# A change to a kernel

A Trainium2 kernel in raw Bass. Each change is traced through the code before it is run; then its result is given, and at the end why.

## The inputs

From the reference program:

~~~python
kernel_name = 'mk_conv_seq_d4_conv_nhwc256_ffa9a0'
~~~

The reference program's inputs, by name, type and shape:

~~~text
x: float32 [2, 64, 64, 256]
L0_conv_Wq: float32 [256, 256]
L0_conv_Wk: float32 [256, 256]
L0_conv_Wv1: float32 [256, 256]
L0_conv_Wv2: float32 [256, 256]
L0_conv_Wo: float32 [256, 256]
L0_conv_ln_agg_g: float32 [256]
L0_conv_ln_agg_b: float32 [256]
L0_conv_W1: float32 [256, 512]
L0_conv_b1: float32 [512]
L0_conv_W2: float32 [512, 256]
L0_conv_b2: float32 [256]
L0_conv_ln_out_g: float32 [256]
L0_conv_ln_out_b: float32 [256]
L1_conv_ln_gamma: float32 [256]
L1_conv_ln_beta: float32 [256]
L1_conv_w_q: float32 [256, 256]
L1_conv_b_q: float32 [256]
L1_conv_w_k: float32 [256, 256]
L1_conv_b_k: float32 [256]
L1_conv_w_v: float32 [256, 256]
L1_conv_b_v: float32 [256]
L1_conv_w_p: float32 [256, 256]
L1_conv_b_p: float32 [256]
L2_conv_Wq: float32 [256, 256]
L2_conv_Wk: float32 [256, 256]
L2_conv_Wv1: float32 [256, 256]
L2_conv_Wv2: float32 [256, 256]
L2_conv_Wo: float32 [256, 256]
L2_conv_ln_agg_g: float32 [256]
L2_conv_ln_agg_b: float32 [256]
L2_conv_W1: float32 [256, 512]
L2_conv_b1: float32 [512]
L2_conv_W2: float32 [512, 256]
L2_conv_b2: float32 [256]
L2_conv_ln_out_g: float32 [256]
L2_conv_ln_out_b: float32 [256]
L3_conv_kernel: float32 [3, 3, 256]
~~~

## The kernel

This version passes the check below. Parts that the changes do not touch are left out, as marked.

~~~python
from contextlib import ExitStack
import numpy as np
import concourse.bass as bass
from concourse import mybir
F32 = mybir.dt.float32
F32R = mybir.dt.float32r
ALU = mybir.AluOpType
ACT = mybir.ActivationFunctionType
AX_X = mybir.AxisListType.X
AX_XY = mybir.AxisListType.XY
P = 128
B, N, E, H = 2, 64, 256, 8
D = E // H
KC = E // P
F = 2 * E
FC = F // P
R = P // D
BANK = 512
PAIRS = N // 2
GROUPS = N // 4
# ... lines 21 to 23 left out
CH = E // 2
# ... lines 25 to 27 left out
TOK = N * N
KT = TOK // P
CHUNK = TOK // BANK
class Step:
    def __init__(self, half, odd, per=2):
        self.half, self.odd, self.per = half, odd, per
    def __add__(self, k):
        return Step(self.half, self.odd + k, self.per)
    def __sub__(self, k):
        return self + -k
    @property
    def slot(self):
        return self.odd % 2
    @property
    def pair(self):
        return self.half + self.odd // 2
    @property
    def number(self):
        return self.half * self.per + self.odd
CREDIT = 96
def after(step, per=1, nth=None):
    return step.number * per + (per if nth is None else nth) + CREDIT
def slot_after(step, dmas=1):
    return (step.pair + 1) * (16 * dmas) + CREDIT
def quarter(sems, n):
    return list(sems)[n::4]
def credit_share(eng, sems, n):
    for sem in quarter(sems, n):
        eng.sem_inc(sem, CREDIT)
def clear_share(eng, sems, n):
    for sem in quarter(sems, n):
        eng.sem_clear(sem)
# ... lines 60 to 84 left out
        @block.sync
        def _(sp):
            clear_share(sp, sems, 3)
def settle(eng, sem):
    eng.sem_inc(sem, 1)
def high_part(lib, to, of):
# ... lines 91 to 98 stand in the diff
        eye = consts["eye"][:, :]
        wv1, wo = sb("wv1", [P, KC, E]), sb("wo", [P, KC, E])
        w1, w2 = sb("w1", [P, KC, F]), sb("w2", [P, FC, E])
        agg_g, agg_b, b1 = sb("agg_g", [P, KC]), sb("agg_b", [P, KC]), sb("b1", [P, FC])
        out_g, out_b, b2 = sb("out_g", [P, E]), sb("out_b", [P, E]), sb("b2", [P, KC])
        v2 = sb("v2", [P, CH, N])
        scores = sb("scores", [P, R * N, N])
        scores_i = scores[:, :, :].rearrange("p (r i) l -> p r i l", r=R)
        neg_max = sb("neg_max", [P, R * N])[:, :]
        neg_max_i = neg_max.rearrange("p (r i) -> p r i", r=R)
        work = sb("work", [P, 15744])
        at = [0]
        def part(n):
            at[0] += n
            assert at[0] <= 15744
# ... lines 114 to 124 stand in the diff
        prod_d = [part(CU * N) for _ in range(2)]
        prod_p = [part(CU * N) for _ in range(2)]
        a_sb = [part(HPOOL * N) for _ in range(2)]
        probs = part(2 * R * N)
        x_pair, x_res, x_pairT, hn, hT, on = (part(E) for _ in range(6))
        o_sb = part(REGIONS * P).rearrange("p (k n) -> p k n", k=REGIONS)
        reluT = part(F)
        small = sb("small", [P, 80])
        sums = [small[:, 16 + 8 * k:24 + 8 * k] for k in range(2)]
        inv = small[:, 40:48]
        stats1, stats2 = small[:, 48:54], small[:, 54:60]
        root, near, rstd, shift = (small[:, 60 + 2 * k:62 + 2 * k] for k in range(4))
        eps = small[:, 70:71]
        x_toks = x.rearrange("b (s i) j c -> b s (i j) c", i=2)
        x_cols = x.rearrange("b r (s j) c -> b s j r c", j=2)
# ... lines 140 to 147 stand in the diff
                 "probs_ready", "a_mm", "a_copy", "d_ready", "p_ready", "unit_mm",
                 "o_copy", "wo_mm", "h0_ready", "stats1", "mean1", "stats2",
                 "mean2", "root", "rstd", "hn_ready", "hT_mm", "hT_copy", "w1_mm",
                 "relu_ready", "w2_mm", "on_ready", "scaled", "out_ready", "out_stored",
                 "settled", "sp_settled")
        s = {k: sem(k) for k in names}
        with nc.Block() as block:
# ... lines 155 to 159 left out
                credit_share(act, s.values(), 1)
            @block.sync
            def _(sp):
                credit_share(sp, s.values(), 2)
            @block.vector
            def _(dve):
# ... lines 166 to 181 stand in the diff
                s_psum = psum[:, 4:8, 0:E]
                @block.sync
                def _(sp):
                    def load(g, i):
                        sp.wait_ge(s["xT_mm"], after(g - 2))
                        for t in range(2):
                            sp.dma_start(x_row[g.slot][:, t, :],
                                         x_toks[bass.ds(b, 1), bass.ds(i * 2 + t, 1)].rearrange("a s p c -> p (a s c)")
                                         ).then_inc(rows_in[g.slot], 16)
                            for j in range(2):
                                sp.dma_start(x_col[g.slot][N * j:N * j + N, t, :],
                                             x_cols[bass.ds(b, 1), bass.ds(i * 2 + t, 1), j].rearrange("a s r c -> r (a s c)")
                                             ).then_inc(cols_in[g.slot], 16)
                    def load_weights(sp):
                        for dst, src in ((wv1, w["Wv1"]), (w1, w["W1"]), (w2, w["W2"])):
                            sp.dma_start(dst[:, :, :], src.rearrange("(k p) n -> p k n", p=P)).then_inc(weights_in, 16)
                        wo_rows = w["Wo"].rearrange("(k h q g) n -> g h q k n", k=REGIONS, h=2, g=4)
                        for g in range(4):
                            for h in range(2):
                                rows = slice(32 * g + 16 * h, 32 * g + 16 * h + 16)
                                sp.dma_start(wo[rows, :, :], wo_rows[g, h]).then_inc(weights_in, 16)
                        for dst, src in ((agg_g, w["ln_agg_g"]), (agg_b, w["ln_agg_b"]), (b1, w["b1"]), (b2, w["b2"])):
                            sp.dma_start(dst[:, :], src.rearrange("(k p) -> p k", p=P), allow_slow_non_contiguous=True).then_inc(weights_in, 16)
                        for dst, src in ((out_g, w["ln_out_g"]), (out_b, w["ln_out_b"])):
                            sp.dma_start(dst[:, :], src.rearrange("(a n) -> a n", a=1).to_broadcast([P, E])).then_inc(weights_in, 16)
                    half = b * (GROUPS // 2)
                    load(Step(half, 0), 0)
                    for dst, src in ((wq, w["Wq"]), (wk, w["Wk"]), (wv2, w["Wv2"])):
                        sp.dma_start(dst, src.rearrange("(k p) n -> p k n", p=P)).then_inc(s["qkv_in"], 16)
                    load(Step(half, 1), 1)
                    load_weights(sp)
                    with sp.Fori(0, GROUPS // 2 - 1) as i:
                        for u in range(2):
                            load(Step(half + i, 2 + u), i * 2 + 2 + u)
                    sp.wait_ge(weights_in, (b + 1) * (16 * WEIGHTS))
# ... lines 217 to 261 stand in the diff
                                        rows = slice(D * r, D * r + D)
                                        mm = nc.tensor.matmul(s_psum[N * t:N * t + N, r, l * N:l * N + N],
                                                              kT[g.slot][rows, t, l * N:l * N + N],
                                                              qT[g.slot][rows, t, l * N:l * N + N],
                                                              start=True, stop=True, tile_position=(D * r, N * t))
                            mm.then_inc(s["scores_mm"], 1)
# ... lines 268 to 315 stand in the diff
                                                  ).then_inc(s["q_copy"], 1)
                    def max_over_l(g, i, u):
                        dve.wait_ge(s["scores_copy"], after(g))
                        dve.wait_ge(s["maxima"], after_maxima(g - 1))
                        nc.vector.tensor_reduce(group_max, scores[:, :, bass.ds((i * 2 + u) * 4, 4)], AX_X, ALU.max
                                                ).then_inc(s["group_max"], 1)
                        dve.wait_ge(s["group_max"], after(g))
                        nc.vector.tensor_tensor(neg_max, neg_max, group_max, ALU.max).then_inc(s["maxima"], 1)
# ... lines 324 to 330 stand in the diff
                    nc.vector.tensor_scalar(neg_max, neg_max, -1.0 / float(np.sqrt(D)), None, ALU.mult
                                            ).then_inc(s["maxima"], 1)
            UNITS = "DDDPDPDPDPDDPDPD"
            NU = len(UNITS)
            ORDINAL = {e: [u for u, what in enumerate(UNITS) if what == e] for e in "DP"}
            ND, NPL = len(ORDINAL["D"]), len(ORDINAL["P"])
# ... lines 337 to 339 left out
            HEADS = [(0, 0), (0, 1), (0, 2), (1, 0), (1, 1), (1, 2), (1, 3), (0, 3)]
            SIDE = [CHANNELS[e][ORDINAL[e].index(u)][0] for u, e in enumerate(UNITS)]
            LAST_FIRST_ROW = max(u for u in range(NU) if SIDE[u] == 0)
            FIRST_SECOND_ROW = min(u for u in range(NU) if SIDE[u] == 1)
            A, OW, T, V, Y, X, Z = (0, 1), 2, 3, 4, 5, 6, 7
# ... lines 345 to 352 left out
            def pair_steps(eng, body):
                half = b * HALF
                def straight(n):
                    body(Step(half, n), n + 1 < PAIRS, 0 <= n < PAIRS, 0 <= n - 1 < PAIRS,
                         0 <= n - 2, n)
                for n in range(-1, 2):
                    straight(n)
                with eng.Fori(0, HALF - 2) as i:
                    for u in range(2):
                        body(Step(half + i, 2 + u), True, True, True, True, i * 2 + 2 + u)
                for n in range(PAIRS - 2, PAIRS + 2):
                    straight(n)
            def single_steps(eng, body):
                first = b * PAIRS
                def straight(n):
                    body(Step(first, n, 1), n + 1 < PAIRS, 0 <= n < PAIRS, 0 <= n - 1 < PAIRS,
                         0 <= n - 2, n)
                for n in range(-1, 2):
                    straight(n)
                with eng.Fori(2, PAIRS - 2) as n:
                    body(Step(first + n, 0, 1), True, True, True, True, n)
                for n in range(PAIRS - 2, PAIRS + 2):
                    straight(n)
            def after_root(n, nth=5, per=5):
                return (n.number + b - 1) * per + nth + CREDIT
# ... lines 378 to 384 left out
            with nc.Block() as block:
                @block.sync
                def _(sp):
                    def load_pair(m, i):
                        sp.wait_ge(s["pairT_mm"], after(m - 1))
                        sp.dma_start(x_pair, x_toks[bass.ds(b, 1), bass.ds(i, 1)].rearrange("a s p c -> p (a s c)")
                                     ).then_inc(s["pair_in"], 16)
                    def load_res(m, i):
                        sp.wait_ge(s["h0_ready"], after(m - 1))
                        sp.dma_start(x_res, x_toks[bass.ds(b, 1), bass.ds(i, 1)].rearrange("a s p c -> p (a s c)")
                                     ).then_inc(s["res_in"], 16)
                    def store(m, i):
                        sp.wait_ge(s["out_ready"], after(m))
                        sp.dma_start(out_toks[bass.ds(b, 1), bass.ds(i, 1)].rearrange("a s p c -> p (a s c)"),
# ... lines 399 to 417 left out
                def _(pe):
                    def unit(n, u):
                        if UNITS[u] == "D":
                            k = ORDINAL["D"].index(u)
                            pe.wait_ge(s["d_ready"], after(n, ND, k + 1))
                            src = prod_d[k % 2]
                        else:
                            k = ORDINAL["P"].index(u)
                            pe.wait_ge(s["p_ready"], after(n, NPL, k + 1))
                            src = prod_p[k % 2]
# ... lines 428 to 432 left out
                        row, first = channels_of(u)
                        for at_ in range(CU):
                            c = first + at_
                            to, g = ((c // 64) * 2 + row) * N, c % 4
# ... lines 437 to 442 left out
                    def body(n, prep, units, dense, last, i):
# ... lines 444 to 479 left out
                        if prep:
                            pe.wait_ge(s["probs_ready"], after(nxt))
                            a_bank = psum[:, T, :].rearrange("p (h j) -> p h j", j=N)
                            for row in range(2):
                                for lo in range(2):
                                    at_, other = HEADS.index((row, lo)), HEADS.index((row, 2 + lo))
# ... lines 486 to 520 left out
                def _(act):
                    def body(n, prep, units, dense, last, i):
# ... lines 523 to 546 left out
                        if prep:
                            act.wait_ge(s["pairT_mm"], after(nxt))
                            act.wait_ge(s["v1_mm"], after(nxt - 1))
                            nc.scalar.activation(x_pairT, psum[:, V, 0:E], ACT.Copy).then_inc(s["pairT_copy"], 1)
# ... lines 551 to 574 left out
                        if prep:
                            act.wait_ge(s["v1_mm"], after(nxt))
                            act.wait_ge(s["v1_diag_zero"], b + 1 + CREDIT)
                            act.wait_ge(s["unit_mm"], after(nxt - 1, NU, LAST_FIRST_ROW + 1))
                            put_v1(0).then_inc(s["v1_low"], 1)
                        if units:
                            act.wait_ge(s["unit_mm"], after(n, NU))
                            act.wait_ge(s["wo_mm"], after(n - 1))
                            nc.scalar.activation(o_sb, psum[:, OW, 0:E].rearrange("p (k n) -> p k n", k=REGIONS),
                                                 ACT.Copy).then_inc(s["o_copy"], 1)
# ... lines 585 to 587 left out
                    def put_v1(row):
                        of = psum[N * row:N * row + N, V, E:2 * E].rearrange("p (k h q g) -> p h k q g", h=2, q=16, g=4)
                        for h in range(2):
                            first = v1_diag[N * h:N * h + N, CH * 32 * row + 16 * h:]
                            to = bass.AP(first.tensor, first.offset,
# ... lines 593 to 597 left out
                def _(dve):
# ... lines 599 to 607 left out
                    def body(n, prep, units, dense, last, i):
                        nxt, prv, old = n + 1, n - 1, n - 2
                        if isinstance(i, int) and i == -1:
                            nc.vector.memset(psum[:, X, E:E + 8], 1.0).then_inc(s["small_set"], 1)
                            nc.vector.memset(eps, EPS_TRI).then_inc(s["small_set"], 1)
                            dve.wait_ge(s["small_set"], b * 2 + 2 + CREDIT)
# ... lines 614 to 667 left out
                    nc.vector.tensor_tensor(b1[:, :], b1[:, :], psum[:, Z, 0:FC], ALU.subtract).then_inc(b1_made, 1)
# ... lines 669 to 683 left out
                    def body(n, prep, units, dense, last, i):
                        old = n - 2
                        if isinstance(i, int) and i == -1:
                            nc.gpsimd.memset(v1_diag, 0.0).then_inc(s["v1_diag_zero"], 1)
                        if units:
                            for u in range(0, 6):
                                unit(n, u)
                        if last:
                            pool.wait_ge(s["on_ready"], after(old))
                            nc.gpsimd.tensor_tensor(on, on, out_g[:, :], ALU.mult).then_inc(s["scaled"], 1)
                            pool.wait_ge(s["scaled"], after(old))
                            nc.gpsimd.tensor_tensor(on, on, out_b[:, :], ALU.add
                                                    ).then_inc(s["out_ready"], 1)
                    pair_steps(pool, body)
        clear(nc, [weights_in, b1_mm, b1_made, b_made, *s.values()])
def global_layer(nc, consts, x, w, xn_dram, q_dram, out):
# ... lines 700 to 703 left out
    with ExitStack() as ctx:
        def sb(what, shape, dtype=F32):
            return ctx.enter_context(nc.sbuf_tensor(f"global_{what}", shape, dtype))
        def sem(what):
            return ctx.enter_context(nc.semaphore(f"global_{what}"))
        psum = ctx.enter_context(nc.psum_tensor("global_psum", [P, 8, BANK], F32))
# ... lines 710 to 712 left out
        gamma, beta, bp, wt = (sb(k, [P, E]) for k in ("gamma", "beta", "bp", "wt"))
# ... lines 714 to 721 left out
        def part(n):
            at[0] += n
            assert at[0] <= 10816
            return work[:, at[0] - n:at[0]]
# ... lines 726 to 731 left out
        wq, wk, wv, wp = (part(KC * E).rearrange("p (k n) -> p k n", k=KC) for _ in range(4))
# ... lines 733 to 735 left out
        rows = [part(TOK) for _ in range(2)]
# ... lines 737 to 760 left out
        with nc.Block() as block:
            WEIGHTS = 10
            @block.sync
            def _(sp):
                for dst, src in ((wq, w["w_q"]), (wk, w["w_k"]), (wv, w["w_v"]), (wp, w["w_p"])):
                    sp.dma_start(dst, src.rearrange("(k p) n -> p k n", p=P)).then_inc(weights_in, 16)
                for dst, src in ((bq, w["b_q"]), (bk, w["b_k"]), (bv, w["b_v"])):
                    sp.dma_start(dst[:, :], src.rearrange("(k p) -> p k", p=P), allow_slow_non_contiguous=True).then_inc(weights_in, 16)
                for dst, src in ((gamma, w["ln_gamma"]), (beta, w["ln_beta"]), (bp, w["b_p"])):
                    sp.dma_start(dst[:, :], src.rearrange("(a n) -> a n", a=1).to_broadcast([P, E])).then_inc(weights_in, 16)
# ... lines 771 to 800 left out
            def _(act):
# ... lines 802 to 804 left out
                nc.scalar.activation(wkT, psum[:, 1, :].rearrange("p (m c) -> p m c", m=KC), ACT.Copy).then_inc(wT_copy, 1)
                act.wait_ge(fold_mm, 1)
                nc.scalar.activation(wv_high[:, :, :], psum[:, 4, :].rearrange("p (k n) -> p k n", k=KC), ACT.Copy).then_inc(folded, 1)
                for k in range(KC):
                    nc.scalar.activation(bqk[:, k:k + 1], psum[:, 7, 8 + 8 * k:9 + 8 * k], ACT.Copy).then_inc(folded, 1)
                nc.scalar.activation(shift_const[:, :], psum[:, 7, 0:1], ACT.Copy, scale=1.0 / E).then_inc(folded, 1)
                nc.scalar.activation(wt[:, :], psum[:, 6, 0:E], ACT.Copy).then_inc(folded, 1)
            @block.vector
            def _(dve):
# ... lines 814 to 823 left out
                high_part(nc.vector, mq_high[:, :, :], mq_psum).then_inc(folded, 1)
                nc.vector.tensor_tensor(bp[:, :], bp[:, :], psum[:, 5, 0:E], ALU.add).then_inc(folded, 1)
                dve.wait_ge(folded, 7)
                nc.vector.tensor_tensor(mq_low[:, :, :], mq_psum, mq_high[:, :, :].bitcast(F32), ALU.subtract).then_inc(folded, 1)
                nc.vector.tensor_tensor(wv_low[:, :, :], wv_psum, wv_high[:, :, :].bitcast(F32), ALU.subtract).then_inc(folded, 1)
# ... lines 829 to 832 left out
        with nc.Fori(0, B) as b:
            def group_steps(eng, body):
                half = b * (G // 2)
                body(Step(half, -3), None, True, False, False)
                body(Step(half, -2), None, True, False, False)
                body(Step(half, -1), None, True, True, False)
                body(Step(half, 0), 0, True, True, True)
                with eng.Fori(0, G // 2 - 2) as i:
                    for u in range(2):
                        body(Step(half + i, 1 + u), i * 2 + 1 + u, True, True, True)
                for g in range(G - 3, G):
                    body(Step(half, g), g, False, g + 1 < G, True)
            with nc.Block() as block:
                @block.sync
                def _(sp):
# ... lines 848 to 855 left out
                    def store_q(g, i):
                        sp.wait_ge(s["q_copy"], after(g, KC))
# ... lines 858 to 874 left out
                    for g in (G - 2, G - 1):
                        sp.wait_ge(xn_stored[g % 2], slot_after(Step(half, g)))
                        settle(sp, s["sp_settled"])
                        sp.wait_ge(q_stored[g % 2], slot_after(Step(half, g), KC))
                    settle(sp, s["sp_settled"])
                XT, QB, VB = ((0, 1), (4, 5)), (2, 3), (6, 7)
                def xT_psum(g):
                    first, last = XT[g.slot]
                    return psum[:, first:last + 1, :]
                @block.vector
                def _(dve):
                    def moments(g):
                        dve.wait_ge(x_loaded[g.slot], slot_after(g))
# ... lines 888 to 909 left out
                    def body(g, i, norms, ahead, now):
                        if norms:
                            moments(g + 3)
                        if ahead:
                            keys = bass.ds((i + 1) * BANK, BANK) if i is not None else slice(0, BANK)
                            dve.wait_ge(s["k_high"], after(g + 1))
                            nc.vector.tensor_tensor(k_low[:, :, keys], xT_psum(g + 1), k_high[:, :, keys].bitcast(F32), ALU.subtract
                                                    ).then_inc(s["k_low"], 1)
                        if norms:
                            inverse(g + 3)
                        if now:
                            tiles = bass.ds(i * T4, T4)
                            dve.wait_ge(s["v_high"], after(g))
                            v_psum = psum[:, VB[0]:VB[1] + 1, :].rearrange("p a (t c) -> p (a t) c", c=E)
                            nc.vector.tensor_tensor(v_low[:, tiles, :], v_psum, v_high[:, tiles, :].bitcast(F32), ALU.subtract
                                                    ).then_inc(s["v_low"], 1)
                    group_steps(dve, body)
                @block.gpsimd
                def _(pool):
                    def body(g):
                        pool.wait_ge(s["centred"], after(g))
                        pool.wait_ge(xn_stored[(g - 2).slot], slot_after(g - 2))
                        pool.wait_ge(s["xT_mm"], after(g - 2))
                        nc.gpsimd.tensor_tensor(xn[g.slot], centred, gamma[:, :].unsqueeze(1).to_broadcast([P, T4, E]),
                                                ALU.mult).then_inc(s["scaled"], 1)
                        pool.wait_ge(s["scaled"], after(g))
                        nc.gpsimd.tensor_tensor(xn[g.slot], xn[g.slot], beta[:, :].unsqueeze(1).to_broadcast([P, T4, E]),
                                                ALU.add).then_inc(s["xn_ready"], 1)
# ... lines 938 to 944 left out
                def _(pe):
                    def body(g, i, norms, ahead, now):
                        if ahead:
                            pe.wait_ge(s["xn_ready"], after(g + 1))
                            pe.wait_ge(s["k_low"], after(g - 1))
                            for k in range(KC):
                                for t in range(T4):
                                    mm = nc.tensor.transpose(psum[:, XT[(g + 1).slot][k], t * P:t * P + P], xn[(g + 1).slot][:, t, k * P:k * P + P], eye)
                            mm.then_inc(s["xT_mm"], 1)
                        if now:
                            pe.wait_ge(s["k_low"], after(g))
                            pe.wait_ge(s["q_copy"], after(g - 1, KC))
                            keys = slice(i * BANK, (i + 1) * BANK)
                            for m in range(KC):
                                for k in range(KC):
                                    for at_, (m_part, x_part) in enumerate(((mq_high, k_high), (mq_high, k_low), (mq_low, k_high))):
                                        mm = nc.tensor.matmul(psum[:, QB[m], :], m_part[:, k, m * P:m * P + P], x_part[:, k, keys],
                                                              start=(k == 0 and at_ == 0), stop=(k == KC - 1 and at_ == 2))
                            mm.then_inc(s["q_mm"], 1)
                            pe.wait_ge(s["v_low"], after(g - 1))
                            for t in range(T4):
                                for k in range(KC):
                                    for at_, (x_part, w_part) in enumerate(((k_high, wv_high), (k_high, wv_low), (k_low, wv_high))):
                                        mm = nc.tensor.matmul(psum[:, VB[t // 2], (t % 2) * E:(t % 2 + 1) * E],
                                                              x_part[:, k, i * BANK + t * P:i * BANK + (t + 1) * P], w_part[:, k, :],
                                                              start=(k == 0 and at_ == 0), stop=(k == KC - 1 and at_ == 2))
                            mm.then_inc(s["v_mm"], 1)
# ... lines 972 to 974 left out
                def _(act):
                    def body(g, i, norms, ahead, now):
                        if ahead:
                            keys = bass.ds((i + 1) * BANK, BANK) if i is not None else slice(0, BANK)
                            act.wait_ge(s["xT_mm"], after(g + 1))
                            nc.scalar.activation(k_high[:, :, keys], xT_psum(g + 1), ACT.Copy).then_inc(s["k_high"], 1)
                        if norms:
                            act.wait_ge(s["mean"], after(g + 3))
                            nc.scalar.activation(root, mv.rearrange("p (t a) -> p a t", a=2)[:, 1], ACT.Sqrt, bias=eps).then_inc(s["root"], 1)
                        if now:
                            act.wait_ge(s["q_mm"], after(g))
                            act.wait_ge(q_stored[(g - 2).slot], slot_after(g - 2, KC))
                            for k in range(KC):
                                nc.scalar.activation(qT_out[g.slot][:, k, :], psum[:, QB[k], :], ACT.Identity,
                                                     bias=bqk[:, k:k + 1]).then_inc(s["q_copy"], 1)
                        if norms:
                            act.wait_ge(s["rstd"], after(g + 3, 5))
                            act.wait_ge(s["scaled"], after(g + 2))
                            for t in range(T4):
                                ins = nc.scalar.activation(centred[:, t, :], x_in[(g + 3).slot][:, t, :], ACT.Identity,
                                                           bias=shift[:, t:t + 1], scale=rstd[:, t:t + 1])
                            ins.then_inc(s["centred"], 1)
                        if now:
                            tiles = bass.ds(i * T4, T4)
                            act.wait_ge(s["v_mm"], after(g))
                            nc.scalar.activation(v_high[:, tiles, :], psum[:, VB[0]:VB[1] + 1, :].rearrange("p a (t c) -> p (a t) c", c=E),
                                                 ACT.Copy).then_inc(s["v_high"], 1)
# ... lines 1002 to 1016 left out
            with nc.Block() as block:
                @block.sync
                def _(sp):
# ... lines 1020 to 1047 left out
                    for m in (KT - 2, KT - 1):
                        sp.wait_ge(y_stored[m % 2], slot_after(Step(half, m)))
                    settle(sp, s["sp_settled"])
                @block.tensor
                def _(pe):
                    def body(n, scores, probs, dense, i):
                        nxt, prv = n + 1, n - 1
                        def run(what, c):
                            if what == "S" and scores:
                                if c == 0:
                                    pe.wait_ge(s["q_low"], after(nxt))
                                if c >= 2:
                                    pe.wait_ge(s["scores_copy"], after(nxt, CHUNK, c - 1))
                                else:
                                    pe.wait_ge(s["scores_copy"], after(nxt - 1, CHUNK, CHUNK + c - 1))
# ... lines 1063 to 1095 left out
                def _(act):
                    def constant_of_rows(m):
                        act.wait_ge(s["wt_prod"], after(m))
                        act.wait_ge(s["scores_copy"], after(m - 2, CHUNK))
                        nc.scalar.activation(xn_wt[m.slot], xn_wt[m.slot], ACT.Identity, bias=shift_const[:, :],
                                             accum_out=row_shift[m.slot]).then_inc(s["row_shift"], 1)
                    def body(n, scores, probs, dense, i):
                        nxt, prv = n + 1, n - 1
                        if isinstance(i, int) and i == -1:
                            constant_of_rows(nxt)
                        for c in range(CHUNK):
                            if scores:
                                act.wait_ge(s["scores_mm"], after(nxt, CHUNK, c + 1))
                                if c == 0:
                                    act.wait_ge(s["pT_mm"], after(nxt - 2, CHUNK))
                                    act.wait_ge(s["row_shift"], after(nxt))
                                nc.scalar.activation(rows[nxt.slot][:, c * BANK:(c + 1) * BANK], psum[:, SB[c % 2], :],
                                                     ACT.Identity, bias=row_shift[nxt.slot]).then_inc(s["scores_copy"], 1)
                        if scores:
                            if not isinstance(i, int) or i + 2 < KT:
                                constant_of_rows(nxt + 1)
                            act.wait_ge(s["neg_max"], after(nxt))
                            for e in range(EXPS):
                                part_ = rows[nxt.slot][:, e * (TOK // EXPS):(e + 1) * (TOK // EXPS)]
                                nc.scalar.activation(part_, part_, ACT.Exp, bias=neg_max[nxt.slot], scale=scale,
                                                     accum_out=sums[nxt.slot][:, e:e + 1]).then_inc(s["exp_ready"], 1)
                    tile_steps(act, body)
                @block.vector
                def _(dve):
                    def split_q(m):
                        dve.wait_ge(qT_loaded[m.slot], slot_after(m))
                        dve.wait_ge(s["scores_mm"], after(m - 2, CHUNK))
                        high_part(nc.vector, q_high[:, m.slot], qT[m.slot]).then_inc(s["q_high"], 1)
# ... lines 1129 to 1131 left out
                    def body(n, scores, probs, dense, i):
# ... lines 1133 to 1137 left out
                        if dense:
# ... lines 1139 to 1141 left out
                            dve.wait_ge(y_stored[(prv - 2).slot], slot_after(prv - 2))
# ... lines 1143 to 1147 left out
                        for at_, op in enumerate(ORDER):
                            what, c = op[0], int(op[1:])
                            if what == "S" and scores:
                                dve.wait_ge(s["scores_copy"], after(nxt, CHUNK, c + 1))
# ... lines 1152 to 1178 left out
                def _(pool):
                    with pool.Fori(0, HALF) as i:
                        for u in range(2):
                            m = Step(b * HALF + i, u)
                            pool.wait_ge(res_loaded[m.slot], slot_after(m))
                            pool.wait_ge(s["row_shift"], after(m - 2))
                            nc.gpsimd.tensor_tensor(xn_wt[m.slot], xn_in[m.slot], wt[:, :], ALU.mult).then_inc(s["wt_prod"], 1)
# ... lines 1186 to 1189 left out
def conv_layer(nc, consts, x, taps, out):
# ... lines 1191 to 1198 left out
    with ExitStack() as ctx:
        def sb(what, shape):
            return ctx.enter_context(nc.sbuf_tensor(f"conv_{what}", shape, F32))
        def sem(what):
            return ctx.enter_context(nc.semaphore(f"conv_{what}"))
        psum = ctx.enter_context(nc.psum_tensor("conv_psum", [P, 8, BANK], F32))
# ... lines 1205 to 1208 left out
        flat = [sb(f"flat{k}", [P, KC, NP * N]) for k in ("left", "middle")]
# ... lines 1210 to 1214 left out
        taps_in, cleared, diag_made, xT_mm, image_copy, flat_copy, summed, back_mm, back_copy = (
            sem(k) for k in ("taps_in", "cleared", "diag_made", "xT_mm", "image_copy", "flat_copy", "summed", "back_mm", "back_copy"))
# ... lines 1217 to 1220 left out
        def rows(of):
# ... lines 1222 to 1226 left out
        with nc.Block() as block:
            @block.sync
            def _(sp):
                def load(g):
                    if g >= X_SLOTS:
                        sp.wait_ge(xT_mm, g - X_SLOTS + 1)
# ... lines 1233 to 1248 left out
            def _(pe):
                def into_image(g):
# ... lines 1251 to 1257 left out
                    mm.then_inc(xT_mm, 1)
                def back(g):
# ... lines 1260 to 1265 left out
                    for t in range(4):
                        for k in range(KC):
                            to = psum[:, 4 + 2 * (g % 2) + t // 2, (t % 2) * E + k * P:(t % 2) * E + k * P + P]
                            nc.tensor.transpose(to, acc[g % 2][:, k, t * P:t * P + P], eye)
                            for q, (dy, _dx, which) in enumerate(DIAG):
                                first = (first_row(g) + 2 * t + dy) * N
# ... lines 1272 to 1281 left out
            def _(act):
                def into_image(g):
                    act.wait_ge(xT_mm, g + 1)
# ... lines 1285 to 1319 left out
            def _(dve):
# ... lines 1321 to 1324 left out
                for g in range(GROUPS_ALL):
# ... lines 1326 to 1328 left out
                    for a, (dy, dx) in enumerate(SUMS):
                        for k in range(KC):
                            if a:
                                dve.wait_ge(summed, g * NS + (a - 1) * KC + k + 1)
                            to, top = rows(acc[g % 2][:, k, :]), first_row(g)
                            nc.vector.scalar_tensor_tensor(
                                out=to, in0=img[:, k, top + dy:top + dy + 8, dx:dx + N], scalar=tap[:, k, dy * 3 + dx:dy * 3 + dx + 1],
                                in1=to if a else img[:, k, top + 1:top + 9, 1:N + 1], op0=ALU.mult, op1=ALU.add).then_inc(summed, 1)
def conv_seq_kernel(nc, x, l0, l1, l2, taps, ident, pick, out):
    x1, x2, x3, xn = (nc.dram_tensor(k, (B, N, N, E), F32).ap() for k in ("x1", "x2", "x3", "xn"))
    q_dram = nc.dram_tensor("qT", (B, KC, P, TOK), F32).ap()
    with ExitStack() as ctx:
        consts = {k: ctx.enter_context(nc.sbuf_tensor(k, shape, F32))
                  for k, shape in (("eye", [P, P]),)}
        consts_in = ctx.enter_context(nc.semaphore("consts_in"))
# ... lines 1344 to 1370 left out
~~~

## The check

Each version is built for the chip and then run in the instruction-level simulator with its race detector on. The run must end, and the outputs must be finite and agree with the reference within bounds. A version can fail by a data race, a semaphore race, a deadlock, NaN or inf, wrong values, a read of memory that it has not written, or a refusal by the build. The simulator fills memory that was never written with NaN and refuses most reads of bytes that still belong to an earlier tile.

## Change 1, to the kernel above

~~~diff
--- before.py
+++ after.py
@@ -91,8 +91,8 @@
     return lib.tensor_copy(to, of)
 def triangle_layer(nc, consts, x, w, out, name):
     with ExitStack() as ctx:
-        def sb(what, shape):
-            return ctx.enter_context(nc.sbuf_tensor(f"{name}_{what}", shape, F32))
+        def sb(what, shape, dtype=F32):
+            return ctx.enter_context(nc.sbuf_tensor(f"{name}_{what}", shape, dtype))
         def sem(what):
             return ctx.enter_context(nc.semaphore(f"{name}_{what}"))
         psum = ctx.enter_context(nc.psum_tensor(f"{name}_psum", [P, 8, BANK], F32))
@@ -114,11 +114,14 @@
             return work[:, at[0] - n:at[0]]
         x_row = [part(2 * E).rearrange("p (t c) -> p t c", t=2) for _ in range(2)]
         x_col = [part(2 * E).rearrange("p (t c) -> p t c", t=2) for _ in range(2)]
-        rowT = part(KC * 2 * P).rearrange("p (k n) -> p k n", k=KC)
-        colT = [part(KC * 4 * N).rearrange("p (k n) -> p k n", k=KC) for _ in range(2)]
+        rowT_high, rowT_low, colT_high, colT_low = (
+            [sb(f"{what}{k}", [P, KC, 2 * P], F32R)[:, :, :] for k in range(2)]
+            for what in ("rowT_high", "rowT_low", "colT_high", "colT_low"))
         kT = [part(2 * 2 * P).rearrange("p (t n) -> p t n", t=2) for _ in range(2)]
         qT = [part(2 * 2 * P).rearrange("p (t n) -> p t n", t=2) for _ in range(2)]
         wq, wk, wv2 = (part(KC * E).rearrange("p (k n) -> p k n", k=KC) for _ in range(3))
+        (wq_high, wq_low), (wk_high, wk_low), (wv2_high, wv2_low) = (
+            [sb(f"{what}_{k}", [P, KC, E], F32R)[:, :, :] for k in ("high", "low")] for what in ("wq", "wk", "wv2"))
         group_max = part(R * N)
         at[0] = 0
         v1_diag = part(E * 32)
@@ -140,8 +143,8 @@
         out_toks = out.rearrange("b (s i) j c -> b s (i j) c", i=2)
         weights_in, b1_mm, b1_made, b_made = (sem(k) for k in ("weights_in", "b1_mm", "b1_made", "b_made"))
         WEIGHTS = 17
-        names = ("qkv_in", "rows_in0", "rows_in1", "cols_in0", "cols_in1", "xT_mm", "rowT_copy",
-                 "colT_copy", "v2_mm", "v2_copy", "qk_mm", "kT_copy", "q_copy",
+        names = ("qkv_in", "rows_in0", "rows_in1", "cols_in0", "cols_in1", "xT_mm", "w_high", "w_low", "rowT_high", "rowT_low",
+                 "colT_high", "colT_low", "v2_mm", "v2_copy", "qk_mm", "kT_copy", "q_copy",
                  "scores_mm", "scores_copy", "group_max", "maxima",
                  "pair_in", "res_in", "v1_diag_zero", "small_set", "pairT_mm",
                  "pairT_copy", "v1_mm", "v1_low", "v1_high", "exp_ready", "inv_ready",
@@ -166,16 +169,20 @@
                 credit_share(dve, s.values(), 3)
         rows_in, cols_in = (s["rows_in0"], s["rows_in1"]), (s["cols_in0"], s["cols_in1"])
         with nc.Fori(0, B) as b:
-            def group_steps(eng, body):
+            def group_steps(eng, body, first=None):
                 half = b * (GROUPS // 2)
-                body(Step(half, -1), None)
-                for g in range(2):
-                    body(Step(half, g), (0, g))
+                def straight(g):
+                    body(Step(half, g), (0, g), g + 2 < GROUPS, 0 <= g + 1 < GROUPS, g >= 0)
+                straight(-2)
+                if first is not None:
+                    first()
+                for g in range(-1, 2):
+                    straight(g)
                 with eng.Fori(0, GROUPS // 2 - 2) as i:
                     for u in range(2):
-                        body(Step(half + i, 2 + u), (i, 2 + u))
+                        body(Step(half + i, 2 + u), (i, 2 + u), True, True, True)
                 for g in (GROUPS - 2, GROUPS - 1):
-                    body(Step(half, g), (0, g))
+                    straight(g)
             with nc.Block() as block:
                 t_bank, qk_bank = (0, 1), (2, 3)
                 v2_psum = psum[:, 4, :].rearrange("p (a n) -> p a n", a=2)
@@ -217,45 +224,50 @@
                     settle(sp, s["sp_settled"])
                 @block.tensor
                 def _(pe):
-                    def body(g, where):
-                        nxt = g + 1
-                        if where is None or g.odd < GROUPS - 1:
-                            pe.wait_ge(rows_in[nxt.slot], slot_after(nxt, 2))
-                            pe.wait_ge(cols_in[nxt.slot], slot_after(nxt, 4))
-                            pe.wait_ge(s["rowT_copy"], after(nxt - 1))
-                            pe.wait_ge(s["colT_copy"], after(nxt - 1))
-                            for bank, src in ((t_bank[0], x_row[nxt.slot]), (t_bank[1], x_col[nxt.slot])):
+                    def products(to, lefts, rights, k):
+                        for at_, (left, right) in enumerate(((0, 0), (0, 1), (1, 0))):
+                            mm = nc.tensor.matmul(to, lefts[left], rights[right], start=(k == 0 and at_ == 0),
+                                                  stop=(k == KC - 1 and at_ == 2))
+                        return mm
+                    def body(g, where, transposes, projects, scores_now):
+                        nxt, far = g + 1, g + 2
+                        if transposes:
+                            pe.wait_ge(rows_in[far.slot], slot_after(far, 2))
+                            pe.wait_ge(cols_in[far.slot], slot_after(far, 4))
+                            pe.wait_ge(s["rowT_low"], after(far - 1))
+                            pe.wait_ge(s["colT_low"], after(far - 1))
+                            for bank, src in ((t_bank[0], x_row[far.slot]), (t_bank[1], x_col[far.slot])):
                                 for k in range(KC):
                                     for t in range(2):
                                         c = (k * 2 + t) * P
                                         mm = nc.tensor.transpose(psum[:, bank, c:c + P], src[:, t, k * P:k * P + P], eye)
                             mm.then_inc(s["xT_mm"], 1)
-                        if where is not None:
+                        if projects:
+                            if where[1] == -1:
+                                pe.wait_ge(s["w_low"], (b + 1) * 3 + CREDIT)
+                            pe.wait_ge(s["colT_low"], after(nxt))
                             pe.wait_ge(s["scores_copy"], after(g - 1))
                             for a in range(2):
                                 for k in range(KC):
-                                    mm = nc.tensor.matmul(v2_psum[:, a, :], colT[g.slot][:, k, a * P:(a + 1) * P],
-                                                          wv2[:, k, :], start=(k == 0), stop=(k == KC - 1))
+                                    cols = slice(a * P, (a + 1) * P)
+                                    mm = products(v2_psum[:, a, :], (colT_high[nxt.slot][:, k, cols], colT_low[nxt.slot][:, k, cols]),
+                                                  (wv2_high[:, k, :], wv2_low[:, k, :]), k)
                             mm.then_inc(s["v2_mm"], 1)
-                        if where is None or g.odd < GROUPS - 1:
-                            if where is None:
-                                pe.wait_ge(s["qkv_in"], (b + 1) * 48 + CREDIT)
-                            pe.wait_ge(s["rowT_copy"], after(nxt))
-                            pe.wait_ge(s["colT_copy"], after(nxt))
-                            pe.wait_ge(s["kT_copy"], after(nxt - 1))
-                            pe.wait_ge(s["q_copy"], after(nxt - 1))
-                            for bank, wt, src in ((qk_bank[0], wq, colT[nxt.slot]),
-                                                  (qk_bank[1], wk, rowT[:, :, :])):
+                            pe.wait_ge(s["rowT_low"], after(nxt))
+                            pe.wait_ge(s["kT_copy"], after(g))
+                            pe.wait_ge(s["q_copy"], after(g))
+                            for bank, high, low, of_high, of_low in (
+                                    (qk_bank[0], wq_high, wq_low, colT_high[nxt.slot], colT_low[nxt.slot]),
+                                    (qk_bank[1], wk_high, wk_low, rowT_high[nxt.slot], rowT_low[nxt.slot])):
                                 for t in range(2):
                                     for k in range(KC):
-                                        mm = nc.tensor.matmul(psum[:, bank, t * 2 * P:(t + 1) * 2 * P],
-                                                              wt[:, k, t * P:t * P + P], src[:, k],
-                                                              start=(k == 0), stop=(k == KC - 1))
+                                        mm = products(psum[:, bank, t * 2 * P:(t + 1) * 2 * P],
+                                                      (high[:, k, t * P:t * P + P], low[:, k, t * P:t * P + P]), (of_high[:, k], of_low[:, k]), k)
                             mm.then_inc(s["qk_mm"], 1)
-                        if where is not None:
+                        if scores_now:
                             pe.wait_ge(s["kT_copy"], after(g))
                             pe.wait_ge(s["q_copy"], after(g))
-                            pe.wait_ge(s["v2_copy"], after(g))
+                            pe.wait_ge(s["v2_copy"], after(nxt if projects else g))
                             for l in range(4):
                                 for r in range(R):
                                     for t in range(2):
@@ -268,48 +280,61 @@
                     group_steps(pe, body)
                 @block.scalar
                 def _(act):
-                    def body(g, where):
-                        nxt = g + 1
-                        if where is None or g.odd < GROUPS - 1:
-                            act.wait_ge(s["xT_mm"], after(nxt))
-                            act.wait_ge(s["qk_mm"], after(nxt - 1))
-                            nc.scalar.activation(rowT[:, :, :], psum[:, t_bank[0], :].rearrange("p (k n) -> p k n", k=KC),
-                                                 ACT.Copy).then_inc(s["rowT_copy"], 1)
-                        if where is not None:
-                            i, u = where
-                            act.wait_ge(s["v2_mm"], after(g))
+                    def split_weights():
+                        act.wait_ge(s["qkv_in"], (b + 1) * 48 + CREDIT)
+                        for high, of in ((wv2_high, wv2), (wq_high, wq), (wk_high, wk)):
+                            nc.scalar.activation(high, of, ACT.Copy).then_inc(s["w_high"], 1)
+                    def body(g, where, transposes, projects, scores_now):
+                        nxt, far = g + 1, g + 2
+                        i, u = where
+                        if transposes:
+                            act.wait_ge(s["xT_mm"], after(far))
+                            act.wait_ge(s["qk_mm"], after(far - 2))
+                            nc.scalar.activation(rowT_high[far.slot], psum[:, t_bank[0], :].rearrange("p (k n) -> p k n", k=KC),
+                                                 ACT.Copy).then_inc(s["rowT_high"], 1)
+                        if projects:
+                            act.wait_ge(s["v2_mm"], after(nxt))
                             for odd in range(2):
                                 of = v2_psum[N * odd:N * odd + N, :, :].rearrange("p a (k h m) -> p h k m a", h=2, m=64)
                                 for h in range(2):
                                     rows = slice(N * h, N * h + N)
-                                    to = v2[rows, :, bass.ds((i * 2 + u) * 4, 4)].rearrange(
+                                    to = v2[rows, :, bass.ds((i * 2 + u + 1) * 4, 4)].rearrange(
                                         "p (k m) (a b) -> p b k m a", m=64, b=2)[:, odd]
                                     ins = nc.scalar.activation(to, of[:, h], ACT.Copy)
                             ins.then_inc(s["v2_copy"], 1)
-                        if where is None or g.odd < GROUPS - 1:
                             act.wait_ge(s["qk_mm"], after(nxt))
                             act.wait_ge(s["scores_mm"], after(nxt - 2))
                             nc.scalar.activation(kT[nxt.slot][:, :, :],
                                                  psum[:, qk_bank[1], :].rearrange("p (t n) -> p t n", t=2),
                                                  ACT.Copy).then_inc(s["kT_copy"], 1)
-                        if where is not None:
+                        if scores_now:
                             act.wait_ge(s["scores_mm"], after(g))
                             nc.scalar.activation(scores_i[:, :, :, bass.ds((i * 2 + u) * 4, 4)],
                                                  s_psum.rearrange("p r (l i) -> p r i l", l=4), ACT.Copy
                                                  ).then_inc(s["scores_copy"], 1)
-                    group_steps(act, body)
+                    group_steps(act, body, split_weights)
                 @block.vector
                 def _(dve):
-                    def body(g, where):
-                        nxt = g + 1
-                        if where is None or g.odd < GROUPS - 1:
-                            dve.wait_ge(s["xT_mm"], after(nxt))
-                            dve.wait_ge(s["v2_mm"], after(nxt - 2))
-                            nc.vector.tensor_copy(colT[nxt.slot], psum[:, t_bank[1], :].rearrange("p (k n) -> p k n", k=KC)
-                                                  ).then_inc(s["colT_copy"], 1)
-                        if where is not None and where[1] > 0:
+                    def split_weights():
+                        for n, (high, low, of) in enumerate(((wv2_high, wv2_low, wv2), (wq_high, wq_low, wq), (wk_high, wk_low, wk))):
+                            dve.wait_ge(s["w_high"], b * 3 + n + 1 + CREDIT)
+                            nc.vector.tensor_tensor(low, of, high.bitcast(F32), ALU.subtract).then_inc(s["w_low"], 1)
+                    def body(g, where, transposes, projects, scores_now):
+                        nxt, far = g + 1, g + 2
+                        if transposes:
+                            row_psum, col_psum = (psum[:, bank, :].rearrange("p (k n) -> p k n", k=KC) for bank in t_bank)
+                            dve.wait_ge(s["xT_mm"], after(far))
+                            dve.wait_ge(s["qk_mm"], after(far - 2))
+                            high_part(nc.vector, colT_high[far.slot], col_psum).then_inc(s["colT_high"], 1)
+                            dve.wait_ge(s["colT_high"], after(far))
+                            nc.vector.tensor_tensor(colT_low[far.slot], col_psum, colT_high[far.slot].bitcast(F32), ALU.subtract
+                                                    ).then_inc(s["colT_low"], 1)
+                            dve.wait_ge(s["rowT_high"], after(far))
+                            nc.vector.tensor_tensor(rowT_low[far.slot], row_psum, rowT_high[far.slot].bitcast(F32), ALU.subtract
+                                                    ).then_inc(s["rowT_low"], 1)
+                        if scores_now and where[1] > 0:
                             max_over_l(g - 1, where[0], where[1] - 1)
-                        if where is None or g.odd < GROUPS - 1:
+                        if projects:
                             dve.wait_ge(s["qk_mm"], after(nxt))
                             dve.wait_ge(s["scores_mm"], after(nxt - 2))
                             nc.vector.tensor_copy(qT[nxt.slot], psum[:, qk_bank[0], :].rearrange("p (t n) -> p t n", t=2)
@@ -324,7 +349,7 @@
                     def after_maxima(g):
                         return g.number + 2 * b + 2 + CREDIT
                     nc.vector.memset(neg_max, float(np.finfo(np.float32).min)).then_inc(s["maxima"], 1)
-                    group_steps(dve, body)
+                    group_steps(dve, body, split_weights)
                     last = Step(b * (GROUPS // 2), GROUPS - 1)
                     max_over_l(last, 0, GROUPS - 1)
                     dve.wait_ge(s["maxima"], after_maxima(last))
~~~

### Trace

1. The hunks, in order.
   - `sb` in `triangle_layer` gains a dtype.
   - `rowT` and `colT` leave `work`. Eight F32R buffers `[P, 2, 256]` replace them, and six F32R weight buffers `[P, 2, 256]` are added. `kT`, `qT`, `wq`, `wk`, `wv2` and `group_max` shift down inside `work`.
   - Semaphores `rowT_copy` and `colT_copy` go. `w_high`, `w_low`, `rowT_high`, `rowT_low`, `colT_high` and `colT_low` arrive.
   - `group_steps` starts at -2 and takes three flags and a `first` hook.
   - PE transposes `g+2` (banks 0, 1), projects `g+1` (banks 4, 2, 3) with three products, and scores `g` (banks 4 to 7).
   - ACT splits weights and rows, copies v2 for `g+1`, then kT and scores.
   - DVE makes the column high part and all low parts, and runs its own `split_weights`.

2. Space, in bytes per partition.
   - `wv1`, `wo`: 2048 each. `w1`, `w2`: 4096 each. Sum 12288.
   - `agg_g`, `agg_b`, `b1`, `b2`: 40. `out_g`, `out_b`: 2048. Running sum 14376.
   - `v2`: 128·64·4 = 32768. `scores`: 4·64·64·4 = 65536. `neg_max`: 1024. `work`: 62976. `small`: 320. `eye`: 512. Running sum 177512.
   - New: 14 buffers of 2048 = 28672. Total 206184.
   - The Trainium skill's SBUF page leaves about 208 KiB, 212992 bytes, after the descriptor scratch. About 6.6 KiB remain, more than small-buffer padding could take.

3. Does `work` still hold the parts? The first phase loses 1536 floats, and the second restarts at `at[0] = 0` unchanged. Shifted parts still overlap only `v1_diag` of the second phase, the phases sit in separate `nc.Block()`s and every shifted part is rewritten in the first phase before its read.

4. Trip flags, with GROUPS = 16. g=-2: transposes group 0 only. g=-1: transposes 1, projects 0. g=0, 1: all three. The `Fori` of 6 trips by 2 covers g=2 to 13, with the last `far` being 15. g=14: no transposes, projects 15, scores 14. g=15: scores only. Each of the 16 groups is transposed, projected and scored once, so every per-group semaphore rises 16 per batch.

5. Start values. For b=0, `after(far - 1)` with far=0 gives -1+1+96 = 96, and `qk_mm` at far-2 gives 95. The credit meets both. For b=1, `after` of number 15 is 112, which is exactly 96+16.

6. Load counts. In the loop, far = `Step(half+i, 4+u)`, pair half+i+2, which is group 2i+4+u. For far=0 the row wait is 32+96 and the column wait 64+96, matching 2 and 4 DMAs. `load(g)` still waits `xT_mm` for g-2, so a slot is rewritten after its transpose and only one group's DMAs count on it at once.

7. Weights.
   - ACT waits `qkv_in` at `(b + 1) * 48 + CREDIT`, three DMAs per batch, then writes three highs in the order wv2, wq, wk.
   - DVE waits `w_high` at 3b+n+1+96 in the same order. That also covers its read of the raw weight.
   - PE waits `w_low` at 3(b+1)+96 under `where[1] == -1`. This falls on the first projection only; in the loop `where[1]` is 2 or 3.
   - The three highs come from ACT, whose queue the skill's PSUM page calls strict FIFO, so intermediate counts name the right buffer.

8. Could PE overwrite banks 0 or 1 while they are being read? It waits `rowT_low` and `colT_low` for far-1. `rowT_low` follows `rowT_high` through `dve.wait_ge(s["rowT_high"], after(far))`, so ACT's and DVE's reads of bank 0 are both over. `colT_low` is preceded by a wait on `colT_high`. ACT reads bank 0 while DVE reads bank 1, and DVE enters bank 0 only after ACT. No two engines meet in one bank.

9. SBUF reuse of the split slots. For far=2, both high writers wait `qk_mm` of group 0. PE issues v2(0) before qk(0), and matmuls complete in order, so all of PE's reads of slot 0 are done. Low writers are DVE instructions behind the same wait. `colT_high` is read back after its own semaphore wait, which the missing interlock between DVE instructions requires.

10. Bank 4 is shared by v2 and the r=0 scores. At g=2, PE waits `scores_copy` of 1 before v2(3), then `v2_copy` of 3 before scores(2). At g=15 it waits `v2_copy` of 15, and the copy of scores 14 must also be finished before scores 15 lands. PE's own waits at g=15 are `kT_copy(15)`, `q_copy(15)` and `v2_copy(15)`, all issued by ACT or DVE in body 14.

11. Following that question: v2(15) in PE body 14 waits `scores_copy` of 13. Scores 14 are written in body 14 to banks 4 to 7, and body 15 writes scores 15 there. ACT body 14 ends with the copy of 14, after `kT_copy(15)`. In middle trips PE's projection block carries `pe.wait_ge(s["scores_copy"], after(g - 1))`, but it now lies inside `if projects:`, and at g=15 `projects` is false. Before the change that wait stood under `if where is not None`, so it also ran at g=15.

12. Does another wait cover it? `kT_copy(15)` waits `scores_mm(13)` and precedes ACT's copy of 14. `q_copy(15)` on DVE waits `qk_mm(15)` and `scores_mm(13)`, after `max_over_l(13)`, which needs only `scores_copy(13)`. `v2_copy(15)` was already met for scores 14. None implies `scores_copy(14)`. PE thus issues scores 15 directly behind scores 14, while ACT's copy starts only once `scores_mm` of 14 arrives. PE writes and ACT reads banks 4 to 7 with no order between them. This happens at the end of each batch.

13. Other trips: at g=14 the wait on `scores_copy(13)` still runs. At g=0 it reads the credited value. The gap is the single final step.

14. Deadlock: PE body g needs the low parts of g+1, made in DVE and ACT body g-1 from `xT_mm(g+1)` and `qk_mm(g-1)`, both earlier on PE. `v2_copy(g+1)` follows the `rowT_high` of g+2, whose transpose precedes it. No cycle.

15. Operands: each row or column subtraction has one PSUM and one SBUF input, each weight subtraction two SBUF inputs, the matmul pairs of `products` are both F32R, and each accumulation group ends before the next starts in its bank. These places are sound.

16. Weighing: the one fault is the lost `scores_copy` wait at g=15. PE rewrites banks 4 to 7 while ACT is due to read scores 14, unordered on every schedule. Wrong scores would be a consequence, but the race detector should report first. The forecast is a data race in PSUM.

Verdict before the run: it fails with a data race (chance of passing: 4 in 100).

### Result

The version failed with a data race.

~~~text
PsumBankConflict: PSUM bank conflict (core 0): PE WRITE(tri0_psum) and the earlier Activation READ(tri0_psum) both use PSUM bank 4, partitions 0-31, and nothing orders them: the earlier instruction is Activation instruction #7 and engine PE is only synchronized with Activation instructions through #5.
Prior Instruction I-1006 : ACT Activation out=[dt.float32@tri0_v2_set+524288:[[8192, 64], [64, 128], [2, 2]]] in=[dt.float32@tri0_psum_set+2112:[[4096, 64], [128, 2], [1, 64], [256, 2]], 0, 1, 0] func=ActivationFunctionType.Copy 
Current Instruction I-488 :  PE Matmult wait:S[tri0_scores_copy]>=R[PE_tmp_386] out=[dt.float32@tri0_psum_set+2048:[[4096, 128], [1, 256]]] in=[dt.float32r@tri0_wv2_high_set:[[512, 128], [1, 256]], dt.float32r@tri0_colT_high1_set:[[512, 128], [1, 128]]] start_tensor_calc=True stop_tensor_calc=False tile_size=(128, 128) tile_position=(0, 0) 
~~~

## Trying a fix

The Activation read covers 64 partitions from element 2112 into `v2_set`: the `odd=0`, `h=1` copy from bank 4. Counting `rowT_high(0)`, three weight highs and `rowT_high(1)` makes five, so #7 copies group 0. The PE write uses `colT_high1` and `wv2_high`: v2(1) in body 0. PE knows #5 through `rowT_low(1)`. Its `scores_copy` wait for group -1 is credit, and `v2_copy(0)` is never awaited, since body -1 has `scores_now` false. Moving v2 to `nxt` set this off; formerly body 0 awaited that copy before its scores. A repair needs `v2_copy` of `g` before v2 of `nxt`, beside the bank's other guard. The related lost guard from steps 11 to 13, `scores_copy(14)` before scores 15, is restored in `scores_now`.

~~~diff
--- before.py
+++ after.py
@@ -248,4 +248,5 @@
                             pe.wait_ge(s["colT_low"], after(nxt))
                             pe.wait_ge(s["scores_copy"], after(g - 1))
+                            pe.wait_ge(s["v2_copy"], after(g))
                             for a in range(2):
                                 for k in range(KC):
@@ -269,4 +270,5 @@
                             pe.wait_ge(s["q_copy"], after(g))
                             pe.wait_ge(s["v2_copy"], after(nxt if projects else g))
+                            pe.wait_ge(s["scores_copy"], after(g - 1))
                             for l in range(4):
                                 for r in range(R):
~~~

Bank 4 is now rewritten by v2 only after both earlier scores and earlier v2 have been copied, and banks 4 to 7 take scores only after the previous copy, including group 15. For group -1 both counts are met by credit or the previous batch's sixteen. Each awaited copy belongs to ACT body g-1, whose inputs PE body g-1 already issued, so no cycle appears. No space is added. Some risk remains in left-out lines and in values the race hid. Chance of passing: 87 in 100.

The patched version passed the check.

The pass shows that with the two waits together the check finds no unordered pair and no third fault. The patched version was not run on a chip, and neither hunk was run alone. The patch cures the fault. Group 1's v2 can no longer overlap the copy of group 0's, nor scores 15 the copy of scores 14. Elsewhere both waits repeat order already there. The split into three products is kept whole.

## Why change 1 failed

One bank and quadrant, two engines, nothing ordering them: that is the message's rule. Before the change, each body's scores waited for its own v2 copy before the next v2 product was issued. The Trainium skill's PSUM page says the chip neither arbitrates nor stalls: an overlap raises `PSUM_COLLISION` and returns wrong reads. An early write destroys v2(0); whether timing hits it was not run.

The trace in hindsight. The outcome was forecast from another place: steps 11 and 12 decided it on g=15, while the reported pair is at g=0. Step 13, "The gap is the single final step", is false, since PE body 0 also lacks a wait. Step 16, "the one fault", is false for the same reason; there are two. Step 10 tried g=2 and g=15 for bank 4 and skipped g=0, where no score block had run before.

The g=15 gap follows from the code, as step 12 found, but the run stopped earlier and did not show it. The patched version closes both.

To carry over. When a software pipeline is deepened and blocks sharing a PSUM bank move under different flags, list for each writer what orders it behind every earlier reader, whether its own wait or a chain of others. Check it at each trip where a flag is false and at the trip after, at the start as well as the end.
